# A change to a kernel

A Trainium2 kernel in raw Bass. Each change is traced through the code before it is run; then its result is given, and at the end why.

## The inputs

The reference program's inputs, by name, type and shape:

~~~text
dense_ctx: float32 [512, 16]
ids: int32 [512, 39]
tbl_0: float32 [1000, 64]
tbl_1: float32 [12500, 64]
tbl_2: float32 [125000, 64]
tbl_3: float32 [12500, 64]
tbl_4: float32 [1000, 64]
tbl_5: float32 [12500, 64]
tbl_6: float32 [125000, 64]
tbl_7: float32 [1250, 64]
tbl_8: float32 [125000, 64]
tbl_9: float32 [1250, 64]
tbl_10: float32 [12500, 64]
tbl_11: float32 [1250, 64]
tbl_12: float32 [1250, 64]
tbl_13: float32 [1000, 64]
tbl_14: float32 [12500, 64]
tbl_15: float32 [1250, 64]
tbl_16: float32 [1000, 64]
tbl_17: float32 [1250, 64]
tbl_18: float32 [12500, 64]
tbl_19: float32 [1000, 64]
tbl_20: float32 [1000, 64]
tbl_21: float32 [1250, 64]
tbl_22: float32 [1250, 64]
tbl_23: float32 [1250, 64]
tbl_24: float32 [1250, 64]
tbl_25: float32 [12500, 64]
tbl_26: float32 [1250, 64]
tbl_27: float32 [1250, 64]
tbl_28: float32 [1250, 64]
tbl_29: float32 [1250, 64]
tbl_30: float32 [1250, 64]
tbl_31: float32 [1250, 64]
tbl_32: float32 [1250, 64]
tbl_33: float32 [1250, 64]
tbl_34: float32 [1000, 64]
tbl_35: float32 [1000, 64]
tbl_36: float32 [1000, 64]
tbl_37: float32 [1000, 64]
tbl_38: float32 [1250, 64]
W_top1: float32 [757, 512]
b_top1: float32 [512]
W_top2: float32 [512, 256]
b_top2: float32 [256]
W_top3: float32 [256, 1]
~~~

## The kernel

This version passes the check below. Lines that stand in the diff are not repeated here, as marked.

~~~python
from contextlib import ExitStack
import numpy as np
import concourse.bass as bass
from concourse import mybir
P = 128
B = 512
D = 64
FIELDS = 39
DENSE = 16
PARTS = 3
SMALL_ROWS = 1280
CMAX = SMALL_ROWS // P
N1, N2 = 512, 256
NB1, NB2 = N1 // P, N2 // P
# ... lines 15 to 25 stand in the diff
    big = [f for f in range(FIELDS) if rows[f] > SMALL_ROWS]
    cols = [-(-rows[f] // P) for f in small]
    groups = []
    at = 0
    while at < len(small):
        n = 1
        while n < GROUP and at + n < len(small) and cols[at + n] == cols[at]:
            n += 1
        groups.append((at, n, cols[at]))
        at += n
    ns, nb = len(small), len(big)
    known = []
    for i in range(ns):
        g = next(g for g, (f0, n, _) in enumerate(groups) if i < f0 + n)
        known.append(next(s for s, last in enumerate(SNAP_AFTER) if g <= last))
    ss = [(("s", i), ("s", j)) for j in range(ns) for i in range(j)]
    sb = [(("s", i), ("b", j)) for i in range(ns) for j in range(nb)]
    bb = [(("b", i), ("b", j)) for j in range(nb) for i in range(j)]
    half = len(SNAP_AFTER) // 2
    def stage(pair):
        return max(known[x[1]] for x in pair if x[0] == "s")
    pairs = [p for p in ss if stage(p) < half] + bb + [p for p in sb if stage(p) < half]
    for s in range(half, len(SNAP_AFTER)):
        pairs += [p for p in ss + sb if stage(p) == s]
    sizes = [sum(1 for p in ss if stage(p) == 0), P, P, P, P]
    sizes.append(len(pairs) - sum(sizes))
    assert max(sizes[:-1]) <= P and sizes[-1] + DENSE <= P
    chunks, at = [], 0
    for n in sizes:
        chunks.append(pairs[at:at + n])
        at += n
    needs = [max(stage(p) for p in chunk if p[0][0] == "s") for chunk in chunks]
    return small, big, cols, groups, chunks, needs
def selectors(chunks, ns, nb):
    use = []
    for c, chunk in enumerate(chunks):
        for side in (0, 1):
            for kind in "sb":
                if any(pair[side][0] == kind for pair in chunk):
                    use.append((c, side, kind))
    return use
def build(nc, rows, idx_big, ids_small, tables, big_tables, dense, w1, w2, vectors, ident_c, group_c, add_c,
          select_c, out):
    f32, bf16, i32 = mybir.dt.float32, mybir.dt.bfloat16, mybir.dt.int32
    ALU = mybir.AluOpType
    ACT = mybir.ActivationFunctionType
    AX = mybir.AxisListType
    small, big, cols, groups, chunks, needs = plan(rows)
    NS, NBIG, NG, NCH = len(small), len(big), len(groups), len(chunks)
    KS, KB = PARTS * NS, PARTS * NBIG
    col0 = [sum(cols[:f]) for f in range(NS + 1)]
# ... lines 77 to 82 stand in the diff
    with ExitStack() as ctx:
        def sb(name, shape, dt):
            return ctx.enter_context(nc.sbuf_tensor(name, shape, dt))
        def sem(name):
            return ctx.enter_context(nc.semaphore(name))
        table = sb("table", [P, col0[NS] * D], f32)
# ... lines 89 to 99 stand in the diff
        col_mask = sb("col_mask", [P, NG, B], bf16)
        masked = sb("masked", [P, 2, B], bf16)
        stack_s = sb("stack_s", [KS, len(SNAP_AFTER), B], bf16)
        idx = sb("idx", [P, TILES * NBIG], i32)
        rows_b = sb("rows_b", [P, TILES, NBIG, D], f32)
        sum_b = sb("sum_b", [P, TILES, NBIG], f32)
        rest_b = sb("rest_b", [P, TILES, NBIG], f32)
# ... lines 107 to 113 stand in the diff
        vec = sb("vec", [P, V_W3 + NB2], f32)
        ident = sb("ident", [P, P], bf16)
        group_rows = sb("group_rows", [NS, NG * P], bf16)
        add_cols = sb("add_cols", [P, NG * KS], bf16)
        select = sb("select", [KS, len(uses) * P], bf16)
        ident_f = sb("ident_f", [P, P], f32)
        h1 = sb("h1", [P, NB1, B], f32)
        h2 = sb("h2", [P, NB2, B], f32)
        y = sb("y", [1, B], f32)
        bank = [ctx.enter_context(nc.psum_tensor(f"bank{i}", [P, 2, B], f32)) for i in range(2)]
        low = [bank[0][:, 0, :], bank[0][:, 1, :], bank[1][:, 0, :], bank[1][:, 1, :]]
# ... lines 125 to 144 stand in the diff
        w1_in = [sem(f"w1_in{c}") for c in range(NCH)]
        ident_made = sem("ident_made")
        table_in = [sem(f"table_in{g}") for g in range(NG)]
        gathered = [sem(f"gathered{t}") for t in range(TILES)]
        out_written = sem("out_written")
        parts_zeroed = sem("parts_zeroed")
        ids_cut, ids_cut_b = sem("ids_cut"), sem("ids_cut_b")
        row_spread, row_copied = sem("row_spread"), sem("row_copied")
        col_spread, col_copied = sem("col_spread"), sem("col_copied")
        onehot_made, mask_made = sem("onehot_made"), sem("mask_made")
        rows_summed, high_made, rest_made, mid_made, parts_made = (
            sem("rows_summed"), sem("high_made"), sem("rest_made"), sem("mid_made"), sem("parts_made"))
        folded = sem("folded")
        picked, masked_made, stacked, snapped = sem("picked"), sem("masked_made"), sem("stacked"), sem("snapped")
        big_summed, big_high, big_rest, big_mid, big_parts = (
# ... lines 160 to 183 stand in the diff
            for g in range(1, NG):
                load_table(g)
                if g == 2:
                    sp.dma_start(select[:, :], select_c).then_inc(select_in, 16)
                if g == 3:
                    load_w1(0)
                if g == 5:
                    load_w1(1)
            for c in range(2, NCH):
# ... lines 193 to 199 stand in the diff
        def _(pool):
            pool.wait_ge(idx_in, 16)
            for t in range(TILES):
                for f in range(NBIG):
                    k = t * NBIG + f
                    nc.gpsimd.indirect_dma_start(
                        rows_b[:, t, f, :], None, big_tables[f],
                        bass.IndirectOffsetOnAxis(ap=idx[:, k:k + 1], axis=0)).then_inc(gathered[t], 16)
        @block.scalar
# ... lines 209 to 223 stand in the diff
                q = n * QUAD
                nc.scalar.copy(col_all[0:q, g % 2, :], SEL_B[0:q, :]).then_inc(col_copied, 1)
# ... lines 226 to 287 stand in the diff
            dve.wait_ge(ids_in, 16)
            nc.vector.tensor_single_scalar(row_i[:, :], ids_s[:, :], P - 1, ALU.bitwise_and).then_inc(ids_cut, 1)
            nc.vector.tensor_single_scalar(col_i[:, :], ids_s[:, :], 7, ALU.logical_shift_right).then_inc(ids_cut, 1)
            dve.wait_ge(ids_cut, 1)
            nc.vector.tensor_copy(row_b[:, :], row_i[:, :]).then_inc(ids_cut_b, 1)
# ... lines 293 to 304 stand in the diff
            def sum_rows(g):
                f0, n, c = groups[g]
                a, b = col0[f0], col0[f0 + n]
                if g in FOLD:
# ... lines 309 to 332 stand in the diff
                dve.wait_ge(picked, g + 1)
                if g >= 2:
# ... lines 335 to 347 stand in the diff
                dve.wait_ge(big_rest, r + 1)
                nc.vector.tensor_copy(parts_b[:, a:b, 1, :], rest_b[:, a:b, :]).then_inc(big_mid, 1)
# ... lines 350 to 413 stand in the diff
                                         start=q == 0, stop=q == D // FOLDED - 1)
                i.then_inc(folded, 1)
            def pick(g):
                f0, n, _ = groups[g]
                pe.wait_ge(onehot_made, g + 1)
                pe.wait_ge(parts_made, g + 1)
                if g >= 1:
                    pe.wait_ge(masked_made, g)
                for j in range(n):
                    i = nc.tensor.matmul(PICK[j * QUAD:(j + 1) * QUAD, :], parts[:, f0 + j, :], onehot[:, f0 + j, :],
                                         start=True, stop=True)
                i.then_inc(picked, 1)
            def stack(g):
                q = groups[g][1] * QUAD
                if g == 0:
                    pe.wait_ge(add_in, 16)
                pe.wait_ge(masked_made, g + 1)
                done = sum(1 for last in SNAP_AFTER if last < g)
                if done:
# ... lines 433 to 530 stand in the diff
    from concourse.bass_utils import run_bass_kernel_spmd
    x = {k: np.asarray(v) for k, v in inputs.items()}
    tbl = [x[f"tbl_{f}"] for f in range(FIELDS)]
    rows = [t.shape[0] for t in tbl]
    small, big, cols, groups, chunks, _ = plan(rows)
    NS, NBIG = len(small), len(big)
    KS, KB = PARTS * NS, PARTS * NBIG
    padded = []
    for f, c in zip(small, cols):
        t = np.concatenate([tbl[f], np.zeros((c * P - rows[f], D), tbl[f].dtype)])
# ... lines 541 to 547 stand in the diff
    field.update({("b", i): f for i, f in enumerate(big)})
    W = x["W_top1"]
    w1 = np.zeros((P, len(chunks), N1), W.dtype)
    for c, chunk in enumerate(chunks):
        at = [upper[tuple(sorted((field[a], field[b])))] for a, b in chunk]
        w1[:len(at), c] = W[at]
    w1[len(chunks[-1]):len(chunks[-1]) + DENSE, -1] = W[W.shape[0] - DENSE:]
    w2 = np.ascontiguousarray(x["W_top2"].reshape(NB1, P, N2).transpose(1, 0, 2))
    slot = np.arange(P) % QUAD
    column = np.where(slot < PARTS * CMAX, slot % CMAX, -1)
    vectors = np.concatenate([
        np.arange(P, dtype=np.float32)[:, None], column.astype(np.float32)[:, None],
        x["b_top1"].reshape(NB1, P).T, x["b_top2"].reshape(NB2, P).T, x["W_top3"].reshape(NB2, P).T], axis=1)
    ident = np.eye(P, dtype=ml_dtypes.bfloat16)
    group_rows = np.zeros((NS, len(groups) * P), ml_dtypes.bfloat16)
    for g, (f0, n, _) in enumerate(groups):
        for j in range(n):
            group_rows[f0 + j, g * P + j * QUAD:g * P + (j + 1) * QUAD] = 1
    uses = selectors(chunks, NS, NBIG)
    add_cols = np.zeros((P, len(groups) * KS), ml_dtypes.bfloat16)
    for g, (f0, n, _) in enumerate(groups):
        for j in range(n):
            for q in range(PARTS * CMAX):
                add_cols[j * QUAD + q, g * KS + q // CMAX * NS + f0 + j] = 1
    select = np.zeros((KS, len(uses) * P), ml_dtypes.bfloat16)
    for u, (c, side, kind) in enumerate(uses):
        for m, pair in enumerate(chunks[c]):
            if pair[side][0] == kind:
                for k in range(PARTS):
                    select[k * (NS if kind == "s" else NBIG) + pair[side][1], u * P + m] = 1
    nc = bacc.Bacc("TRN2", target_bir_lowering=False, num_devices=1)
    arrays = {
        "idx_big": idx_big, "ids_small": ids_small, "small_tables": tables,
        "dense": np.ascontiguousarray(x["dense_ctx"].T), "w1": w1, "w2": w2, "vectors": vectors,
        "ident": ident, "group_rows": group_rows, "add_cols": add_cols, "select": select,
    }
    for f in big:
        arrays[f"big_table_{f}"] = tbl[f]
    ap = {n: nc.dram_tensor("in_" + n, a.shape, mybir.dt.from_np(a.dtype), kind="ExternalInput").ap() for n, a in arrays.items()}
    out = nc.dram_tensor("y_out", (B, 1), mybir.dt.float32, kind="ExternalOutput").ap()
    build(nc, rows, ap["idx_big"], ap["ids_small"], ap["small_tables"], [ap[f"big_table_{f}"] for f in big],
          ap["dense"], ap["w1"], ap["w2"], ap["vectors"], ap["ident"], ap["group_rows"], ap["add_cols"], ap["select"], out)
    r = run_bass_kernel_spmd(nc, [{"in_" + n: a for n, a in arrays.items()}], core_ids=[0])
    return r.results[0]["y_out"]
~~~

## The check

Each version is built for the chip and then run in the instruction-level simulator with its race detector on. The run must end, and the outputs must be finite and agree with the reference within bounds. A version can fail by a data race, a semaphore race, a deadlock, NaN or inf, wrong values, a read of memory that it has not written, or a refusal by the build. The simulator fills memory that was never written with NaN and refuses most reads of bytes that still belong to an earlier tile. The race detector takes semaphore waits and drains, with what follows from them, as order. Queue order serves between TensorE's matmuls and transposes, except in the row-tile case below; on another engine it does not order a compute instruction's write after an earlier compute instruction's read, whatever the distance. It also counts as data races, when nothing orders them, two engines on one PSUM bank and 32-partition quadrant, reads included; two matmuls from different row tiles of one tiling mode into one bank and quadrant; and two Pool instructions in which different Q7 cores both read or both write the same 16 partitions, the cores being counted from each operand's start partition. A wait on an engine's compute instruction covers its earlier compute instructions. Most reads of SBUF or PSUM bytes last written under another tensor's name are refused, padding included.

## Change 1, to the kernel above

~~~diff
--- before.py
+++ after.py
@@ -15,11 +15,11 @@
 TILES = B // P
 GROUP = 4
 QUAD = 32
+HALF = B // 2
 assert PARTS * CMAX <= QUAD
-A0, A1 = 0, 384
-B0, B1 = 384, 512
+RANGES = [(0, 256), (256, 384), (384, 512)]
 SNAP_AFTER = [3, 5, 6, 7]
-FOLD = ()
+FOLD = (1, 3)
 FOLDED = 8
 def plan(rows):
     small = sorted((f for f in range(FIELDS) if rows[f] <= SMALL_ROWS), key=lambda f: (-rows[f], f))
@@ -77,6 +77,9 @@
     uses = selectors(chunks, NS, NBIG)
     early = [c for c in range(NCH) if all(b[0] == "s" for _, b in chunks[c])]
     late = [c for c in range(NCH) if c not in early]
+    picks = [(c, 0, B) for c in early] + [(c, a, b) for a, b in RANGES for c in late]
+    E, L = len(early), len(late)
+    assert max(b - a for a, b in RANGES) <= HALF and max(FOLD, default=0) <= SNAP_AFTER[0]
     assert len(early) == 2 and len(late) == 4 and len(SNAP_AFTER) == 4 and SNAP_AFTER[-1] == NG - 1
     NP5 = len(chunks[-1])
     V_P, V_C, V_B1, V_B2, V_W3 = 0, 1, 2, 2 + NB1, 2 + NB1 + NB2
@@ -89,11 +92,11 @@
         row_sum = sb("row_sum", [P, col0[NS]], f32)
         rest = sb("rest", [P, 2, GROUP * CMAX], f32)
         parts = sb("parts", [P, NS, QUAD], bf16)
-        ids_s = sb("ids_s", [NS, B], i32)
-        row_i = sb("row_i", [NS, B], i32)
-        col_i = sb("col_i", [NS, B], i32)
-        row_b = sb("row_b", [NS, B], bf16)
-        col_b = sb("col_b", [NS, B], bf16)
+        ids_s = sb("ids_s", [P, B], i32)
+        row_i = sb("row_i", [P, B], i32)
+        col_i = sb("col_i", [P, B], i32)
+        row_b = sb("row_b", [P, B], bf16)
+        col_b = sb("col_b", [P, B], bf16)
         row_all = sb("row_all", [P, 2, GROUP, B], bf16)
         col_all = sb("col_all", [P, 2, B], bf16)
         onehot = sb("onehot", [P, NS, B], bf16)
@@ -107,7 +110,6 @@
         parts_b = sb("parts_b", [P, TILES, PARTS, NBIG], bf16)
         stack_b = sb("stack_b", [KB, B], bf16)
         factor = sb("factor", [P, 2, B], f32)
-        factor_b = sb("factor_b", [P, 2, 2, P], f32)
         z = sb("z", [P, NCH, B], f32)
         w1_s = sb("w1_s", [P, NCH, N1], f32)
         w2_s = sb("w2_s", [P, NB1, N2], f32)
@@ -125,20 +127,13 @@
         high = [ctx.enter_context(nc.psum_tensor(f"bank{i}", [P, B], f32)) for i in range(4, 8)]
         PICK, STACK = high[0], high[2]
         SEL_A, SEL_B = high[1], high[3]
+        SEL = (SEL_A, SEL_B)
         sel_b = [x[:, :].rearrange("p (s c n) -> p s c n", s=2, c=2) for x in (SEL_A, SEL_B)]
         def adder(g):
             return add_cols[:, g * KS:(g + 1) * KS]
         def selector(c, side, kind, m):
             u = uses.index((c, side, kind))
             return select[0:KS if kind == "s" else KB, u * P:u * P + m]
-        def both_factors(to, c, cols_to, m, a, b, s):
-            for side in (0, 1):
-                mine = [kind for kind in "sb" if (c, side, kind) in uses]
-                for kind in mine:
-                    src = stack_s[:, s, a:b] if kind == "s" else stack_b[:, a:b]
-                    i = nc.tensor.matmul(to[side][0:m, cols_to[side]], selector(c, side, kind, m), src,
-                                         start=kind == mine[0], stop=kind == mine[-1])
-            return i
         ids_in, idx_in, ident_in, vec_in, group_in = (
             sem("ids_in"), sem("idx_in"), sem("ident_in"), sem("vec_in"), sem("group_in"))
         add_in, select_in, dense_in, w2_in = sem("add_in"), sem("select_in"), sem("dense_in"), sem("w2_in")
@@ -160,24 +155,25 @@
             sem("big_summed"), sem("big_high"), sem("big_rest"), sem("big_mid"), sem("big_parts"))
         big_turned, big_stacked = sem("big_turned"), sem("big_stacked")
         selected, factor_copied, z_made = sem("selected"), sem("factor_copied"), sem("z_made")
-        selected_b, factor_copied_b, z_made_b = sem("selected_b"), sem("factor_copied_b"), sem("z_made_b")
         l1_done, h1_made, l2_done, h2_made, l3_done, y_made = (
             sem("l1_done"), sem("h1_made"), sem("l2_done"), sem("h2_made"), sem("l3_done"), sem("y_made"))
-        halves = [0]
-        for _, n, _ in groups:
-            halves.append(halves[-1] + -(-n // 2))
         block = ctx.enter_context(nc.Block())
+        def factors(k):
+            c, a, b = picks[k]
+            if b - a > HALF:
+                return SEL_A[:, 0:b - a], SEL_B[:, 0:b - a]
+            return SEL[k % 2][:, 0:b - a], SEL[k % 2][:, HALF:HALF + b - a]
         @block.sync
         def _(sp):
             def load_table(g):
-                f0, n, _ = groups[g]
+                f0, n, c = groups[g]
                 for f in range(f0, f0 + n):
-                    a, b = col0[f] * D, col0[f + 1] * D
-                    sp.dma_start(table[:, a:b], tables[:, a:b]).then_inc(table_in[g], 16)
+                    for h in range(2):
+                        a, b = (col0[f] + h * c // 2) * D, (col0[f] + (h + 1) * c // 2) * D
+                        sp.dma_start(table[:, a:b], tables[:, a:b]).then_inc(table_in[g], 16)
             def load_w1(c):
                 sp.dma_start(w1_s[:, c, :], w1[:, c, :]).then_inc(w1_in[c], 16)
             sp.dma_start(ids_s[:, :], ids_small).then_inc(ids_in, 16)
-            sp.dma_start(group_rows[:, :], group_c).then_inc(group_in, 16)
             sp.dma_start(vec[:, :], vectors).then_inc(vec_in, 16)
             load_table(0)
             sp.dma_start(add_cols[:, :], add_c).then_inc(add_in, 16)
@@ -193,7 +189,7 @@
                 load_w1(c)
             sp.dma_start(z[NP5:NP5 + DENSE, NCH - 1, :], dense).then_inc(dense_in, 16)
             sp.dma_start(w2_s[:, :, :], w2).then_inc(w2_in, 16)
-            sp.wait_ge(y_made, 2)
+            sp.wait_ge(y_made, len(RANGES))
             sp.dma_start(out.rearrange("b one -> one b"), y[:, :]).then_inc(out_written, 16)
             sp.wait_ge(out_written, 16)
         @block.gpsimd
@@ -209,15 +205,17 @@
         def _(act):
             act.dma_start(idx[:, :], idx_big).then_inc(idx_in, 16)
             act.dma_start(ident[:, :], ident_c).then_inc(ident_in, 16)
+            act.dma_start(group_rows[:, :], group_c).then_inc(group_in, 16)
             def copy_spread(g):
                 _, n, _ = groups[g]
                 if g >= 2:
                     act.wait_ge(onehot_made, g - 1)
+                act.wait_ge(row_spread, g + 1)
                 for h in range(2):
                     m = min(2, n - 2 * h)
                     if m > 0:
-                        act.wait_ge(row_spread, halves[g] + h + 1)
-                        nc.scalar.copy(row_all[:, g % 2, 2 * h:2 * h + m, :], bank[h][:, 0:m, :]).then_inc(row_copied, 1)
+                        i = nc.scalar.copy(row_all[:, g % 2, 2 * h:2 * h + m, :], bank[h][:, 0:m, :])
+                i.then_inc(row_copied, 1)
                 act.wait_ge(col_spread, g + 1)
                 if g >= 2:
                     act.wait_ge(mask_made, g - 1)
@@ -226,62 +224,79 @@
             def snap(s):
                 act.wait_ge(stacked, SNAP_AFTER[s] + 1)
                 nc.scalar.copy(stack_s[:, s, :], STACK[0:KS, :]).then_inc(snapped, 1)
-            def copy_factor(c, a, b):
+            def copy_factor(k):
+                c, a, b = picks[k]
                 m = len(chunks[c])
-                act.wait_ge(selected, c + 1)
-                if c >= 2:
-                    act.wait_ge(z_made, c - 1)
-                nc.scalar.copy(factor[0:m, c % 2, a:b], SEL_A[0:m, a:b]).then_inc(factor_copied, 1)
+                act.wait_ge(selected, k + 1)
+                if k >= 2:
+                    act.wait_ge(z_made, k - 1)
+                nc.scalar.copy(factor[0:m, k % 2, 0:b - a], factors(k)[0][0:m]).then_inc(factor_copied, 1)
             def sum_big(t):
                 act.wait_ge(gathered[t], 16 * NBIG)
                 for f in range(NBIG):
                     i = nc.scalar.activation(rows_b[:, t, f, :], rows_b[:, t, f, :], ACT.Copy,
                                              accum_out=sum_b[:, t, f:f + 1])
                 i.then_inc(big_summed, 1)
-            def copy_turned(r, a, b):
+            def copy_turned(r):
+                a, b = RANGES[r]
                 act.wait_ge(big_turned, r + 1)
-                nc.scalar.copy(stack_b[:, a:b], SEL_B[0:KB, a:b]).then_inc(big_stacked, 1)
-            def relu1(r, a, b):
+                nc.scalar.copy(stack_b[:, a:b], factors(E + r * L)[0][0:KB]).then_inc(big_stacked, 1)
+            def relu1(r):
+                a, b = RANGES[r]
                 for n in range(NB1):
                     act.wait_ge(l1_done, r * NB1 + n + 1)
                     nc.scalar.activation(h1[:, n, a:b], low[n][:, a:b], ACT.Relu,
                                          bias=vec[:, V_B1 + n:V_B1 + n + 1]).then_inc(h1_made, 1)
-            def relu2(r, a, b):
+            def relu2(r):
+                a, b = RANGES[r]
                 for m in range(NB2):
                     act.wait_ge(l2_done, r * NB2 + m + 1)
                     nc.scalar.activation(h2[:, m, a:b], (PICK, STACK)[m][:, a:b], ACT.Relu,
                                          bias=vec[:, V_B2 + m:V_B2 + m + 1]).then_inc(h2_made, 1)
+            def copy_y(r):
+                a, b = RANGES[r]
+                act.wait_ge(l3_done, r + 1)
+                nc.scalar.copy(y[:, a:b], PICK[0:1, a:b]).then_inc(y_made, 1)
+            copy_spread(0)
             act.wait_ge(ident_in, 16)
             nc.scalar.copy(ident_f[:, :], ident[:, :]).then_inc(ident_made, 1)
-            for g in range(NG):
+            for g in range(1, NG):
                 copy_spread(g)
-                if g == 4:
+                if g == 6:
                     sum_big(0)
+            act.wait_ge(vec_in, 16)
             snap(0)
-            copy_factor(0, 0, B)
+            copy_factor(0)
             sum_big(1)
             snap(1)
-            copy_factor(1, 0, B)
-            act.wait_ge(vec_in, 16)
+            copy_factor(1)
+            copy_turned(0)
+            copy_factor(2)
             snap(2)
+            copy_factor(3)
+            snap(3)
+            copy_factor(4)
+            copy_factor(5)
             sum_big(2)
-            copy_turned(0, A0, A1)
-            copy_factor(late[0], A0, A1)
-            snap(3)
-            for c in late[1:]:
-                copy_factor(c, A0, A1)
-            relu1(0, A0, A1)
-            copy_turned(1, B0, B1)
-            for h in range(2):
-                act.wait_ge(selected_b, h + 1)
-                nc.scalar.copy(factor_b[:, h, :, :], sel_b[h][:, 0, :, :]).then_inc(factor_copied_b, 1)
-            relu2(0, A0, A1)
-            act.wait_ge(l3_done, 1)
-            nc.scalar.copy(y[:, A0:A1], PICK[0:1, A0:A1]).then_inc(y_made, 1)
-            relu1(1, B0, B1)
-            relu2(1, B0, B1)
-            act.wait_ge(l3_done, 2)
-            nc.scalar.copy(y[:, B0:B1], SEL_A[0:1, B0:B1]).then_inc(y_made, 1)
+            copy_turned(1)
+            relu1(0)
+            copy_factor(6)
+            copy_factor(7)
+            relu2(0)
+            copy_factor(8)
+            copy_factor(9)
+            copy_y(0)
+            copy_turned(2)
+            relu1(1)
+            copy_factor(10)
+            copy_factor(11)
+            relu2(1)
+            copy_factor(12)
+            copy_factor(13)
+            copy_y(1)
+            relu1(2)
+            relu2(2)
+            copy_y(2)
         @block.vector
         def _(dve):
             nc.vector.memset(parts[:, :, :], 0.0).then_inc(parts_zeroed, 1)
@@ -293,12 +308,13 @@
             dve.wait_ge(ids_cut, 2)
             nc.vector.tensor_copy(col_b[:, :], col_i[:, :]).then_inc(ids_cut_b, 1)
             dve.wait_ge(vec_in, 16)
-            def make_masks(g):
+            def make_onehot(g):
                 f0, n, _ = groups[g]
-                q = n * QUAD
-                dve.wait_ge(row_copied, halves[g + 1])
+                dve.wait_ge(row_copied, g + 1)
                 nc.vector.tensor_scalar(onehot[:, f0:f0 + n, :], row_all[:, g % 2, 0:n, :], vec[:, V_P:V_P + 1],
                                         None, ALU.is_equal).then_inc(onehot_made, 1)
+            def make_mask(g):
+                q = groups[g][1] * QUAD
                 dve.wait_ge(col_copied, g + 1)
                 nc.vector.tensor_scalar(col_mask[0:q, g, :], col_all[0:q, g % 2, :], vec[0:q, V_C:V_C + 1],
                                         None, ALU.is_equal).then_inc(mask_made, 1)
@@ -309,24 +325,28 @@
                     dve.wait_ge(folded, FOLD.index(g) + 1)
                     src = SEL_A[:, 0:(b - a) * FOLDED].rearrange("p (r e) -> p r e", e=FOLDED)
                 else:
-                    dve.wait_ge(table_in[g], 16 * n)
+                    dve.wait_ge(table_in[g], 32 * n)
                     src = table[:, a * D:b * D].rearrange("p (r d) -> p r d", d=D)
                 nc.vector.tensor_reduce(row_sum[:, a:b], src, AX.X, ALU.add).then_inc(rows_summed, 1)
-            def split_sums(g):
+            def split_sums(g, step):
                 f0, n, c = groups[g]
                 s = row_sum[:, col0[f0]:col0[f0 + n]].rearrange("p (f c) -> p f c", c=c)
                 part = [parts[:, f0:f0 + n, k * CMAX:k * CMAX + c] for k in range(PARTS)]
                 r = rest[:, g % 2, 0:n * c].rearrange("p (f c) -> p f c", c=c)
-                dve.wait_ge(rows_summed, g + 1)
-                if g == 0:
-                    dve.wait_ge(parts_zeroed, 1)
-                nc.vector.tensor_copy(part[0], s).then_inc(high_made, 1)
-                dve.wait_ge(high_made, g + 1)
-                nc.vector.tensor_tensor(r, s, part[0], ALU.subtract).then_inc(rest_made, 1)
-                dve.wait_ge(rest_made, g + 1)
-                nc.vector.tensor_copy(part[1], r).then_inc(mid_made, 1)
-                dve.wait_ge(mid_made, g + 1)
-                nc.vector.tensor_tensor(part[2], r, part[1], ALU.subtract).then_inc(parts_made, 1)
+                if step == 0:
+                    dve.wait_ge(rows_summed, g + 1)
+                    if g == 0:
+                        dve.wait_ge(parts_zeroed, 1)
+                    nc.vector.tensor_copy(part[0], s).then_inc(high_made, 1)
+                elif step == 1:
+                    dve.wait_ge(high_made, g + 1)
+                    nc.vector.tensor_tensor(r, s, part[0], ALU.subtract).then_inc(rest_made, 1)
+                elif step == 2:
+                    dve.wait_ge(rest_made, g + 1)
+                    nc.vector.tensor_copy(part[1], r).then_inc(mid_made, 1)
+                else:
+                    dve.wait_ge(mid_made, g + 1)
+                    nc.vector.tensor_tensor(part[2], r, part[1], ALU.subtract).then_inc(parts_made, 1)
             def mask_picked(g):
                 q = groups[g][1] * QUAD
                 dve.wait_ge(mask_made, g + 1)
@@ -335,13 +355,19 @@
                     dve.wait_ge(stacked, g - 1)
                 nc.vector.tensor_tensor(masked[0:q, g % 2, :], PICK[0:q, :], col_mask[0:q, g, :],
                                         ALU.mult).then_inc(masked_made, 1)
-            def multiply(c, a, b):
+            def multiply(k):
+                c, a, b = picks[k]
                 m = len(chunks[c])
-                dve.wait_ge(factor_copied, c + 1)
-                nc.vector.tensor_tensor(z[0:m, c, a:b], factor[0:m, c % 2, a:b], SEL_B[0:m, a:b],
+                dve.wait_ge(factor_copied, k + 1)
+                nc.vector.tensor_tensor(z[0:m, c, a:b], factor[0:m, k % 2, 0:b - a], factors(k)[1][0:m],
                                         ALU.mult).then_inc(z_made, 1)
-            def split_big(r, a, b):
+            def sum_big(t):
+                dve.wait_ge(gathered[t], 16 * NBIG)
+                nc.vector.tensor_reduce(sum_b[:, t, :], rows_b[:, t, :, :], AX.X, ALU.add).then_inc(big_summed, 1)
+            def split_big(r):
+                a, b = (x // P for x in RANGES[r])
                 s = sum_b[:, a:b, :]
+                dve.wait_ge(big_summed, b)
                 nc.vector.tensor_copy(parts_b[:, a:b, 0, :], s).then_inc(big_high, 1)
                 dve.wait_ge(big_high, r + 1)
                 nc.vector.tensor_tensor(rest_b[:, a:b, :], s, parts_b[:, a:b, 0, :], ALU.subtract).then_inc(big_rest, 1)
@@ -350,64 +376,65 @@
                 dve.wait_ge(big_mid, r + 1)
                 nc.vector.tensor_tensor(parts_b[:, a:b, 2, :], rest_b[:, a:b, :], parts_b[:, a:b, 1, :],
                                         ALU.subtract).then_inc(big_parts, 1)
-            make_masks(0)
-            make_masks(1)
+            make_onehot(0)
+            make_mask(0)
             for g in range(NG):
                 sum_rows(g)
-                split_sums(g)
-                for c in early:
-                    if g == SNAP_AFTER[needs[c]] + 1:
-                        multiply(c, 0, B)
-                if g + 2 < NG:
-                    make_masks(g + 2)
-                mask_picked(g)
-            dve.wait_ge(big_summed, A1 // P)
-            split_big(0, A0 // P, A1 // P)
-            for c in late:
-                multiply(c, A0, A1)
-            t = TILES - 1
-            dve.wait_ge(gathered[t], 16 * NBIG)
-            nc.vector.tensor_reduce(sum_b[:, t, :], rows_b[:, t, :, :], AX.X, ALU.add).then_inc(big_summed, 1)
-            dve.wait_ge(big_summed, TILES)
-            split_big(1, t, t + 1)
-            for h in range(2):
-                dve.wait_ge(factor_copied_b, h + 1)
-                for i in range(2):
-                    c = late[2 * h + i]
-                    m = len(chunks[c])
-                    nc.vector.tensor_tensor(z[0:m, c, B0:B1], factor_b[0:m, h, i, :], sel_b[h][0:m, 1, i, :],
-                                            ALU.mult).then_inc(z_made_b, 1)
+                if g == 5:
+                    multiply(0)
+                if g == 6:
+                    split_big(0)
+                if g == 7:
+                    multiply(1)
+                split_sums(g, 0)
+                if g >= 1:
+                    mask_picked(g - 1)
+                elif g == 0:
+                    make_onehot(1)
+                split_sums(g, 1)
+                if g >= 1 and g + 1 < NG:
+                    make_onehot(g + 1)
+                split_sums(g, 2)
+                if g + 1 < NG:
+                    make_mask(g + 1)
+                split_sums(g, 3)
+            mask_picked(NG - 1)
+            for k in range(2, 6):
+                multiply(k)
+            split_big(1)
+            for k in range(6, 10):
+                multiply(k)
+            sum_big(TILES - 1)
+            split_big(2)
+            for k in range(10, 14):
+                multiply(k)
         @block.tensor
         def _(pe):
             def spread(g):
                 f0, n, _ = groups[g]
-                for h in range(2):
-                    if n > 2 * h:
-                        if g >= 1:
-                            pe.wait_ge(row_copied, halves[g - 1] + h + 1)
-                        for j in range(2 * h, min(2 * h + 2, n)):
-                            i = nc.tensor.matmul(bank[h][:, j - 2 * h, :],
-                                                 ident[0:NS, f0 + j:f0 + j + 1].broadcast_to([NS, P]),
-                                                 row_b[:, :], start=True, stop=True)
-                        i.then_inc(row_spread, 1)
+                if g >= 1:
+                    pe.wait_ge(row_copied, g)
+                for j in range(n):
+                    q = slice(j * QUAD, (j + 1) * QUAD)
+                    k = j * QUAD + f0 + j
+                    i = nc.tensor.matmul(low[j], ident[q, k:k + 1].broadcast_to([QUAD, P]), row_b[q, :],
+                                         start=True, stop=True)
+                i.then_inc(row_spread, 1)
                 if g == 0:
                     pe.wait_ge(group_in, 16)
                 if g >= 1:
                     pe.wait_ge(col_copied, g)
                 i = nc.tensor.matmul(SEL_B[0:n * QUAD, :], group_rows[:, g * P:g * P + n * QUAD],
-                                     col_b[:, :], start=True, stop=True)
+                                     col_b[0:NS, :], start=True, stop=True)
                 i.then_inc(col_spread, 1)
             def fold(g):
                 f0, n, _ = groups[g]
                 a, b = col0[f0], col0[f0 + n]
-                pe.wait_ge(table_in[g], 16 * n)
+                pe.wait_ge(table_in[g], 32 * n)
                 if g == FOLD[0]:
                     pe.wait_ge(ident_made, 1)
                 else:
                     pe.wait_ge(rows_summed, FOLD[FOLD.index(g) - 1] + 1)
-                used = sum(1 for c in early if SNAP_AFTER[needs[c]] < g)
-                if used:
-                    pe.wait_ge(factor_copied, used)
                 src = table[:, a * D:b * D].rearrange("p (r q e) -> p r q e", q=D // FOLDED, e=FOLDED)
                 for q in range(D // FOLDED):
                     i = nc.tensor.matmul(SEL_A[:, 0:(b - a) * FOLDED], ident_f[:, :], src[:, :, q, :],
@@ -433,98 +460,140 @@
                     pe.wait_ge(snapped, done)
                 nc.tensor.matmul(STACK[0:KS, :], adder(g)[0:q, :], masked[0:q, g % 2, :],
                                  start=g == 0, stop=g == NG - 1, skip_group_check=True).then_inc(stacked, 1)
-            def select_pairs(c, a, b):
-                pe.wait_ge(snapped, needs[c] + 1)
-                if c == 0:
+            def free_banks(k):
+                if k == 0:
+                    pe.wait_ge(col_copied, NG)
+                    if FOLD:
+                        pe.wait_ge(rows_summed, FOLD[-1] + 1)
+                elif k <= E:
+                    pe.wait_ge(z_made, k)
+                else:
+                    pe.wait_ge(z_made, k - 1)
+            def select_pairs(k):
+                c, a, b = picks[k]
+                m, s = len(chunks[c]), needs[c]
+                pe.wait_ge(snapped, s + 1)
+                if k == 0:
                     pe.wait_ge(select_in, 16)
-                    pe.wait_ge(col_copied, NG)
-                else:
-                    pe.wait_ge(z_made, c)
-                folds = sum(1 for g in FOLD if g <= SNAP_AFTER[needs[c]])
-                if folds:
-                    pe.wait_ge(rows_summed, FOLD[folds - 1] + 1)
-                both_factors((SEL_A, SEL_B), c, (slice(a, b),) * 2, len(chunks[c]), a, b, needs[c]).then_inc(selected, 1)
-            def turn_big(r, a, b):
+                if k >= E:
+                    pe.wait_ge(big_stacked, (k - E) // L + 1)
+                free_banks(k)
+                for side, to in enumerate(factors(k)):
+                    mine = [kind for kind in "sb" if (c, side, kind) in uses]
+                    for kind in mine:
+                        src = stack_s[:, s, a:b] if kind == "s" else stack_b[:, a:b]
+                        i = nc.tensor.matmul(to[0:m], selector(c, side, kind, m), src,
+                                             start=kind == mine[0], stop=kind == mine[-1])
+                i.then_inc(selected, 1)
+            def turn_big(r):
+                a, b = RANGES[r]
                 pe.wait_ge(big_parts, r + 1)
+                free_banks(E + r * L)
+                to = factors(E + r * L)[0]
                 for t in range(a // P, b // P):
-                    i = nc.tensor.matmul(SEL_B[0:KB, t * P:(t + 1) * P], parts_b[:, t, :, :], ident[:, :],
+                    i = nc.tensor.matmul(to[0:KB, t * P - a:(t + 1) * P - a], parts_b[:, t, :, :], ident[:, :],
                                          start=True, stop=True)
                 i.then_inc(big_turned, 1)
-            def layer1(c, a, b, count=None):
+            def layer1(k):
+                c, a, b = picks[k]
+                if k == 0:
+                    pe.wait_ge(row_copied, NG)
                 if c == NCH - 1:
                     pe.wait_ge(dense_in, 16)
                 pe.wait_ge(w1_in[c], 16)
-                k = len(chunks[c]) + (DENSE if c == NCH - 1 else 0)
+                pe.wait_ge(z_made, k + 1)
+                rows_c = len(chunks[c]) + (DENSE if c == NCH - 1 else 0)
                 for n in range(NB1):
-                    if count is not None and c == late[0]:
-                        pe.wait_ge(h1_made, count + n + 1)
-                    w = nc.tensor.matmul(low[n][:, a:b], w1_s[0:k, c, n * P:(n + 1) * P], z[0:k, c, a:b],
+                    if k > E and (k - E) % L == 0:
+                        pe.wait_ge(h1_made, ((k - E) // L - 1) * NB1 + n + 1)
+                    w = nc.tensor.matmul(low[n][:, a:b], w1_s[0:rows_c, c, n * P:(n + 1) * P], z[0:rows_c, c, a:b],
                                          start=c == 0, stop=c == NCH - 1, skip_group_check=True)
                     if c == NCH - 1:
                         w.then_inc(l1_done, 1)
-            def early_layer1(c):
-                pe.wait_ge(z_made, c + 1)
-                if c == 0:
-                    pe.wait_ge(row_copied, halves[NG])
-                layer1(c, 0, B)
-            def layer2(r, a, b):
+            def layer2(r):
+                a, b = RANGES[r]
                 if r == 0:
                     pe.wait_ge(w2_in, 16)
+                else:
+                    pe.wait_ge(y_made, r)
                 for m in range(NB2):
                     for n in range(NB1):
                         pe.wait_ge(h1_made, r * NB1 + n + 1)
                         w = nc.tensor.matmul((PICK, STACK)[m][:, a:b], w2_s[:, n, m * P:(m + 1) * P], h1[:, n, a:b],
                                              start=n == 0, stop=n == NB1 - 1)
                     w.then_inc(l2_done, 1)
-            def layer3(r, to, a, b):
+            def layer3(r):
+                a, b = RANGES[r]
                 for m in range(NB2):
-                    pe.wait_ge(h2_made, r * NB2 + m + 1)
-                    w = nc.tensor.matmul(to[0:1, a:b], vec[:, V_W3 + m:V_W3 + m + 1], h2[:, m, a:b],
+                    pe.wait_ge(h2_made, (r + 1) * NB2)
+                    w = nc.tensor.matmul(PICK[0:1, a:b], vec[:, V_W3 + m:V_W3 + m + 1], h2[:, m, a:b],
                                          start=m == 0, stop=m == NB2 - 1)
                 w.then_inc(l3_done, 1)
             pe.wait_ge(ident_in, 16)
             pe.wait_ge(ids_cut_b, 2)
-            ahead = 3
-            for g in range(ahead):
-                spread(g)
-            for g in range(NG):
-                if g in FOLD:
-                    fold(g)
-                pick(g)
-                for x in (ahead + 2 * g, ahead + 2 * g + 1):
-                    if x < NG:
-                        spread(x)
-                for c in early:
-                    if g == SNAP_AFTER[needs[c]] + 1:
-                        early_layer1(c)
-                stack(g)
-                for c in early:
-                    if g == SNAP_AFTER[needs[c]]:
-                        select_pairs(c, 0, B)
-            turn_big(0, A0, A1)
-            pe.wait_ge(big_stacked, 1)
-            select_pairs(late[0], A0, A1)
-            for i, c in enumerate(late):
-                if i + 1 < len(late):
-                    select_pairs(late[i + 1], A0, A1)
-                pe.wait_ge(z_made, c + 1)
-                layer1(c, A0, A1)
-            layer2(0, A0, A1)
-            turn_big(1, B0, B1)
-            pe.wait_ge(big_stacked, 2)
-            for h in range(2):
-                for i in range(2):
-                    c = late[2 * h + i]
-                    w = both_factors((sel_b[h][:, 0, i, :], sel_b[h][:, 1, i, :]), c, (slice(0, P),) * 2, P, B0, B1,
-                                     len(SNAP_AFTER) - 1)
-                w.then_inc(selected_b, 1)
-            layer3(0, PICK, A0, A1)
-            for i, c in enumerate(late):
-                pe.wait_ge(z_made_b, i + 1)
-                layer1(c, B0, B1, 0)
-            pe.wait_ge(y_made, 1)
-            layer2(1, B0, B1)
-            layer3(1, SEL_A, B0, B1)
+            spread(0)
+            spread(1)
+            spread(2)
+            fold(1)
+            pick(0)
+            spread(3)
+            stack(0)
+            pick(1)
+            spread(4)
+            fold(3)
+            stack(1)
+            pick(2)
+            spread(5)
+            stack(2)
+            pick(3)
+            spread(6)
+            spread(7)
+            stack(3)
+            pick(4)
+            select_pairs(0)
+            stack(4)
+            pick(5)
+            layer1(0)
+            stack(5)
+            pick(6)
+            select_pairs(1)
+            stack(6)
+            pick(7)
+            turn_big(0)
+            layer1(1)
+            select_pairs(2)
+            select_pairs(3)
+            stack(7)
+            layer1(2)
+            layer1(3)
+            select_pairs(4)
+            select_pairs(5)
+            layer1(4)
+            turn_big(1)
+            layer1(5)
+            select_pairs(6)
+            select_pairs(7)
+            layer2(0)
+            layer1(6)
+            select_pairs(8)
+            layer1(7)
+            select_pairs(9)
+            layer3(0)
+            layer1(8)
+            turn_big(2)
+            layer1(9)
+            select_pairs(10)
+            select_pairs(11)
+            layer2(1)
+            layer1(10)
+            select_pairs(12)
+            layer1(11)
+            select_pairs(13)
+            layer3(1)
+            layer1(12)
+            layer1(13)
+            layer2(2)
+            layer3(2)
 def kernel(**inputs):
     import ml_dtypes
     import concourse.bacc as bacc
@@ -541,7 +610,9 @@
         padded.append(t.reshape(c, P, D).transpose(1, 0, 2).reshape(P, c * D))
     tables = np.concatenate(padded, axis=1)
     ids = x["ids"]
-    ids_small = np.ascontiguousarray(ids[:, small].T)
+    ids_small = np.zeros((P // QUAD, QUAD, B), ids.dtype)
+    ids_small[:, :NS] = ids[:, small].T
+    ids_small = ids_small.reshape(P, B)
     idx_big = np.ascontiguousarray(ids[:, big].reshape(TILES, P, NBIG).transpose(1, 0, 2).reshape(P, TILES * NBIG))
     upper = {pair: k for k, pair in enumerate(zip(*np.triu_indices(FIELDS, k=1)))}
     field = {("s", i): f for i, f in enumerate(small)}
~~~

### Trace

1. Hunks in order.
   - Constants: `RANGES` replaces A/B, `FOLD = (1, 3)`, `HALF = 256`.
   - `picks`: 2 early picks (k=0,1), then 4 per range (k=2..5, 6..9, 10..13).
   - `ids_s` to `col_b` grow to P partitions; `factor_b` and `both_factors` go.
   - `factors(k)`: both banks for k=0,1; otherwise both sides in `SEL[k % 2]`, at columns 0 and 256.
   - SP: table loads in halves; `group_rows` moves to the ACT queue; `y_made` target 3.
   - ACT: one `row_copied` per group, new order.
   - DVE: masks and splits interleaved, `sum_big(3)`, new order.
   - PE: row-tiled `spread`, folds, `free_banks`, new order.
   - Host: ids repeated in four quadrants.

2. Sizes. `sizes` needs 741 pairs: first + 512 + last, with last ≤ 112 and first ≤ 128, so first lies in 117..128. Only 16 fields give C(16,2)=120, so groups 0..3 hold 4 each and the last chunk has 109 (+16 dense = 125). Two early chunks need C(n1,2) ≥ 248, so n1 is 23 or 24 after group 5. Two groups remain, so NS is 25..32 and NBIG 7..14.

3. Does the spread pick the right row? `k = j * QUAD + f0 + j`, with ids repeated every 32 partitions. For g=0, j=3: k=99, partition 96+3, feature 3. The index is at most 31, so k is at most 127. `ident[q, k:k+1]` has its one inside q. All 128 partitions of `row_b` come from the full-height DMA and cuts. Values ≤127 are exact in bf16.

4. Row tiles. Tile j writes `low[j]`, one bank each, so no two row tiles share a bank. The column spread is K=NS ≤ 32 into `SEL_B`, again its own bank. Reuse: `pe.wait_ge(row_copied, g)` precedes the next spread, and layer1(0) has `row_copied, NG`. The single increment on the last matmul is sound: the Trainium skill's TensorE page says matmuls complete in program order. Starts at 0/32/64/96 are the legal tile rows on that page.

5. First trips. PE spreads 0,1,2 need `row_copied` 1, 2; ACT copy_spread(0), (1) have no DVE wait. fold(1) needs `ident_made`, which follows copy_spread(0). DVE g=0 makes onehot 1, mask 1 and parts 1. pick(0) runs; DVE g=1 waits folded 1, which PE issued before pick(0). spread(3) needs copy_spread(2), which needs onehot_made 1 and mask_made 1. No cycle.

6. Middle trips. spread(7) needs `row_copied` 7: copy_spread(6) waits onehot_made 5 and mask_made 5, made in DVE g=3, which needs picked 3 and folded 2, both earlier on PE. copy_spread(7) needs onehot_made 6, from DVE g=4 after picked 4 and stacked 2: present. snap(0) then waits stacked 4, select_pairs(0) waits snapped 1 and col_copied 8. DVE g=5 runs `multiply(0)` before mask_picked(4); PE placed select_pairs(0) before stack(4). DVE g=6 `split_big(0)` needs big_summed 2, and ACT's sum_big(1) follows copy_factor(0). DVE g=7 multiply(1) needs select_pairs(1), which PE puts before stack(6). This closes.

7. Does select_pairs(2) need a snapshot ACT takes later? ACT does copy_factor(2) before snap(2), so needs[2] ≤ 1 is required. Chunk 2 ends at pair 376. The tightest case from step 2 has at least 253+21+161=435 pairs before stage 2. Chunk 3 must need ≤2, as select_pairs(3) precedes stack(7): it ends at 504, while stage ≤2 holds at least 595 in the small cases checked (NS=28, n1=23, one in group 6). stack(7) waits snapped 3; snap(2) follows copy_factor(2), whose pick PE has issued.

8. SEL banks. `free_banks(k)`: k=1 waits z_made 1, k=2 waits 2, k=3 waits 2 (picks 0 and 1 done), k=4 waits 3 (pick 2 done, the last on `SEL_A`). DVE's multiply waits `factor_copied, k + 1`, so ACT and DVE never read one bank together for a pick; z_made then covers both. turn_big uses k=2, 6, 10, all `SEL_A`, with the same waits, and select_pairs waits `big_stacked`. `factor[k % 2]` is rewritten after z_made k-1. The second side's start clears bits in the first side's bank, but the first side's group is finished, and the PSUM page says only bits are cleared.

9. Folds. fold(1) and fold(3) write `SEL_A`; the second waits rows_summed 2 and select_pairs(0) waits rows_summed 4. Width is at most 40*8=320 columns, under one bank. The output is 2-D while `src[:, :, q, :]` is 3-D with an equal count. The printed code does not show a shape check that would object, and the counts match element for element.

10. Layer outputs. layer1(6) writes `low[n]` after h1_made n+1, layer1(10) after 4+n+1. `start=c == 0` at full width set the bits for all ranges, so late chunks add. layer2(0) reuses PICK after masked_made 8 (stack(7)) and STACK after snap(3), covered by the later h1_made from ACT. layer3 waits both relu2 calls; layer2(1) waits y_made 1.

11. Tail. turn_big(1) needs big_parts 2: multiply(5), then split_big(1) with big_summed 3, and ACT sum_big(2) follows copy_factor(5); select_pairs(5) is earlier on PE. copy_factor(6) follows relu1(0), whose layer1(5) is earlier. layer3(0) needs relu2(0) after copy_factor(7): select 7 issued. turn_big(2) needs multiply(9), from select 9 issued before. layer2(2) needs y_made 2 after copy_factor(13), also issued. ACT copy_y(2) ends at 3.

12. `big_summed` has two writers. DVE's own increment comes after its waits for 2 and 3, so those are met by ACT alone; wait 4 needs all four. No ambiguity.

13. `rest[g % 2]` rewrite: step 1 of g follows mask_picked(g-1), which waits picked g, and pick(g-1) waited parts_made g. The older read is covered. `masked` waits stacked g-1.

14. Table halves. `h * c // 2` gives 0..c//2..c, an exact cover, and both waits became `32 * n`. For c=1 the first half would be empty. The printed shapes give no table ≤128 rows, so this does not arise.

15. Weighing. No race, cycle or wrong slice was found. The riskiest new access is both factors sharing one SEL bank, closed by `pe.wait_ge(z_made, k - 1)` with DVE's `factor_copied` wait. What stays open is the newly active 3-D fold operand. The forecast is a pass.

Verdict before the run: it passes the check (chance of passing: 75 in 100).

### Result

The version passed the check.

## Why change 1 passed

A near version deadlocked:

~~~text
DeadlockException: Deadlock detected!
simulate(): machine quiescent with 12 timeline(s) still parked — deadlock:
  Core 0: PE waits for DVE, DVE waits for PE.
  Core 0: PE is stuck at I-787 (Matmult, kernel.py:493): z_made (Sem157) is 1 and must be >= 2. DVE I-597 (TensorTensor, kernel.py:362) would add 1, but comes 5 instructions after I-588, where DVE is stuck; 12 more instructions would add to it.
  Core 0: DVE is stuck at I-588 (EventSemaphore, just before kernel.py:356): picked (Sem144) is 6 and must be >= 7. PE I-798 (Matmult, kernel.py:449) would add 1, but comes 8 instructions after I-787, where PE is stuck; 1 more instruction would add to it.
[cut]
~~~

From that version to this one:

~~~diff
--- before.py
+++ after.py
@@ -269,7 +269,7 @@
             copy_factor(0)
             sum_big(1)
-            copy_turned(0)
             snap(1)
             copy_factor(1)
+            copy_turned(0)
             copy_factor(2)
             snap(2)
@@ -385,4 +385,6 @@
                 if g == 6:
                     split_big(0)
+                if g == 7:
+                    multiply(1)
                 split_sums(g, 0)
                 if g >= 1:
@@ -397,5 +399,4 @@
                     make_mask(g + 1)
                 split_sums(g, 3)
-            multiply(1)
             mask_picked(NG - 1)
             for k in range(2, 6):
@@ -554,11 +555,11 @@
             pick(5)
             layer1(0)
-            turn_big(0)
             stack(5)
             pick(6)
             select_pairs(1)
-            layer1(1)
             stack(6)
             pick(7)
+            turn_big(0)
+            layer1(1)
             select_pairs(2)
             select_pairs(3)
~~~

The tightest place is the first turn of the big rows. `turn_big(0)` calls `free_banks(E + r * L)`, which is `free_banks(2)`. With E = 2, the branch `elif k <= E` makes it wait for `z_made` 2, so `multiply(1)` must finish first. That needs `select_pairs(1)` on PE and `copy_factor(1)` on ACT. This version issues `select_pairs(1)` before `turn_big(0)`, and `copy_factor(1)` before `copy_turned(0)`, so everything the turn depends on is ahead of it.

The near version put `turn_big(0)` before `stack(5)`, `pick(6)` and `select_pairs(1)`. The message shows PE waiting for `z_made` 2 at I-787, likely the first matmul of `turn_big(0)`, because the `picked` increment to 7, `pick(6)` at I-798, is still behind it. DVE is stuck at I-588 in `mask_picked(6)`, waiting for `picked` 7, with the missing `z_made` increment at I-597, five instructions later. The near version's ACT order held a second cycle: `copy_turned(0)` stood before `copy_factor(1)`, while `turn_big(0)` needs the product of that copy. That cycle alone was not run.

The rule comes from the code and message: a wait placed ahead of the instructions that must satisfy it, on an in-order queue, never ends.

On a chip. No chip run of this version is shown, and a pass in the simulator leaves that open.

The trace in hindsight. The forecast was right. Steps 6, 8 and 11 carried it, but the decisive link is only half stated: step 8 says turn_big has "the same waits", and no step sets `z_made` 2 for `turn_big(0)` against `select_pairs(1)` on PE, or `copy_turned(0)` against `copy_factor(1)` on ACT.

Step 7 is false in "The tightest case from step 2 has at least 253+21+161=435": 23 fields plus two groups of at most 4 give NS at most 31, so NBIG is at least 8 and the minimum is 253+28+184 = 465. The conclusion stands, since 376 is below both.

Step 9 left the fold operand's shape open; the pass shows that it did not stop the tested input. Step 9 rested on unseen builder behaviour.

To carry over. When a bank-reuse wait is shared by a helper such as `free_banks`, compute its value for each caller and check that the instructions producing it precede that call on PE, and precede its consumer on ACT. Do this whenever calls in hand-ordered queues are moved.
